# A change to a kernel

A Trainium2 kernel in raw Bass. Each change is traced through the code before it is run; then its result is given, and at the end why.

## The inputs

The reference program's inputs, by name, type and shape:

~~~text
x: float32 [8, 256, 1024]
itok_B_0_2: int32 [8]
itok_B_0_23: int32 [8]
L0_cond_W: float32 [1024, 1024]
L0_cond_lora_A: float32 [5, 1024, 32]
L0_cond_lora_B_w: float32 [1024, 32]
L1_cond_W: float32 [1024, 1024]
L1_cond_b: float32 [1024]
L1_cond_lora_As: float32 [32, 1024, 16]
L1_cond_lora_Bs: float32 [32, 16, 1024]
~~~

## The kernel

This version passes the check below. Parts that the changes do not touch are left out, as marked.

~~~python
import itertools
from contextlib import ExitStack
import concourse.bass as bass
from concourse import mybir
ACT = mybir.ActivationFunctionType
ALU = mybir.AluOpType
F32 = mybir.dt.float32
F32R = mybir.dt.float32r
T = 512
NK = 8
NO = 8
R = 32
NB = 8
NRAW = 2
LOAD_RATE = 300.0
SLOW = 1.08
WARM = 8
S0, S1 = 16.0 / 32.0, 32.0 / 16.0
PASSES = ((0, 0), (0, 1), (1, 0))
ORDER = (("A11", "B11"), ("A12", "B21"), ("S1", "T1"), ("S4", "B22"), ("S2", "T2"), ("S3", "T3"), ("A22", "T4"))
class Token:
    def __init__(self):
# ... lines 23 to 27 left out
        self.lane, self.waits, self.emit, self.token, self.took = lane, waits, emit, token, took
# ... lines 29 to 31 left out
    def __init__(self):
        self.jobs = []
# ... lines 34 to 93 left out
def bass_blocks(nc, x, labels, w0, a0, b0, w1, bias, a1, b1, out):
    ctx = ExitStack()
    with ctx:
        def sb(name, shape, dt, where=None):
            return (where or ctx).enter_context(nc.sbuf_tensor(name, shape, dt))
        def sem(name):
            return ctx.enter_context(nc.semaphore(name))
        wb = {n: sb("w_" + n, [128, 4, 512], F32) for n in ("A11", "A12", "A21", "B11", "B12", "B21", "B22")}
        bstk_home = ExitStack()
        wb["A22"] = sb("w_A22", [128, 4, 512], F32, bstk_home)
        bstk_home.close()
        bstk = [sb(f"bstk{n}", [128, 1024], F32R) for n in range(2)]
        mb = {n: sb("m_" + n, [128, 4, 512], F32) for n in ("11", "12", "21", "22")}
        small = ExitStack()
        a1hl = sb("a1hl", [128, NK, 2, 128], F32R, small)
# ... lines 109 to 115 left out
        ar = [[sb(f"ar{h}{j}", [128, 4, 4, 128], F32R) for j in "hl"] for h in range(2)]
        br = [sb(f"br{j}", [128, NB, 512], F32R) for j in "hl"]
        side = [sb(f"side{j}", [128, 2, 512], F32R) for j in "hl"]
        astk = sb("astk", [128, 2, NK, 128], F32R)
        ctile = sb("ctile", [128, NK, 128], F32)
        fsrc = sb("fsrc", [128, 128], F32R)
        fstk = sb("fstk", [128, 2, 128], F32R)
        dstk = sb("dstk", [128, 1024], F32R)
        temps = ExitStack()
        dtmp = [sb(f"dtmp{n}", [R, 512], F32, temps) for n in range(3)]
        ones = sb("ones", [128, 128], F32, temps)
        ftmp = sb("ftmp", [R, 256], F32, temps)
        temps.close()
        pstk = [[sb(f"pstk{n}{l}", [128, T], F32R) for l in range(2)] for n in range(2)]
        raw = [sb(f"raw{n}", [128, 512], F32) for n in range(NRAW)]
        eye = sb("eye", [128, 128], F32)
        bias_t = sb("bias_t", [128, NO], F32)
        label_t = sb("label_t", [1, 16], mybir.dt.int32)
        ps = [ctx.enter_context(nc.psum_tensor(f"ps{i}", [128, 512], F32)) for i in range(8)]
        s_pe, s_act, s_dve, s_pool = sem("s_pe"), sem("s_act"), sem("s_dve"), sem("s_pool")
# ... lines 136 to 140 left out
        counts, tokens, label = {}, {}, {}
        plan = Plan()
        def tk(*name):
            return tokens.setdefault(name, Token())
        def alias(name, other):
            tokens[name] = tk(*other)
        def act(waits, emit, token, took):
            plan.put("act", waits, emit, token, took)
        def dve(waits, emit, token, took):
            plan.put("dve", waits, emit, token, took)
        def pool(waits, emit, token, took):
            plan.put("pool", waits, emit, token, took)
        def transfer(waits, pairs, s, token, kb, numbers=(), top=0, count=1):
            def emit(eng):
                for i in numbers:
                    if i not in label:
                        label[i] = eng.value_load(label_t[:, i:i + 1], min_val=0, max_val=top)
                for dst, src in pairs():
                    eng.dma_start(dst, src).then_inc(s, 16)
            plan.put("sp", list(waits) + ([tk("labels")] if numbers else []), emit, token, 0.45 * count)
            plan.jobs[-1].kb = kb
            counts[s] = counts.get(s, 0) + 16 * count
            token.sem, token.value = s, counts[s]
        bank_free = {}
        def pe(out_ap, lhs, rhs, start, waits=(), name=None):
            n = 1
            for s in rhs.shape[1:]:
                n *= s
            plan.put("pe", waits, (out_ap, lhs, rhs, start), tk(*name) if name else Token(), max(n / 2400 + 0.0133, 0.107))
            plan.jobs[-1].named = bool(name)
        def take(bank):
            return bank_free.pop(bank, [])
        tk("warm").made, tk("warm").end = True, 4.0
        dve([], lambda e: e.memset(fstk[:, :, :].bitcast(F32), 0.0), tk("fzero"), 0.3)
        dve([], lambda e: e.memset(ones[:, :], 1.0), tk("ones"), 0.2)
        pool([tk("ones")], lambda e: e.affine_select(
            eye[:, :], ones[:, :], [[-1, 128]], ALU.is_equal, 0.0, base=0, channel_multiplier=1), tk("eye"), 0.4)
        dve([], lambda e: e.memset(astk[:, :, :, 64:128].bitcast(F32), 0.0), tk("zero"), 0.9)
        transfer([], lambda: [(bias_t[:, :], bias)], s_bias, tk("bias"), 4)
        where = {}
        def split(waits, spare, src, hi, lo, h, l, wide=1, scale=1.0):
            act(waits + spare, lambda e: e.activation(hi, src, ACT.Copy, scale=scale), h, 0.2 + 0.43 * wide)
            dve([h], lambda e: e.tensor_tensor(lo, src, hi.bitcast(F32), ALU.subtract), l, 0.15 + 0.54 * wide)
# ... lines 184 to 194 left out
        def slot(n, k):
            return (4 * n + k) % NB
# ... lines 197 to 203 left out
        def b_tile(n, k, j):
            return br[j][:, slot(n, k), :]
        PAIRS = ((0, 1), (2, 3))
        def split_operands(n, groups=PAIRS):
            for ks in groups:
                split_b(n, ks)
                split_a(n, ks)
        def combine(stage, name, one, other, op, place, spare, groups=PAIRS):
# ... lines 212 to 222 left out
        def xbank(stage, i):
            return 4 * (stage % 2) + i
        def ybank(stage, i):
            return 4 - 4 * (stage % 2) + i
        def bank_of(n, i):
            stage, p = n // 7, n % 7
            if p in (0, 4, 5, 6):
                return xbank(stage, i)
            turn = ((0, 1, 1, 0) if p == 1 else (1, 0, 1, 0)) if stage == 0 else (1, 3, 1, 3) if p == 2 else (0, 1, 3, 2)
            return ybank(stage, turn[i])
        def step(n, i, k, end=None, passes=PASSES, cols=slice(0, 512), other=None, more=()):
            p, bank = n % 7, bank_of(n, i) if other is None else other
            fresh = p < 4 or other is not None
            for a, b in passes:
                begins = k == 0 and (a, b) == (0, 0)
                waits = [tk("A", a, n, k), tk("B", b, n, k)]
                if (n, k, a, b) == (0, 0, 0, 0):
                    waits = [tk("Ac", 0, 0), tk("B", 0, 0, 0), tk("Bc", 0, 0)] if i == 0 else waits
                if begins:
                    waits = (take(bank) if fresh else [tk("kept", n - 4 if p == 4 else n - 1, i)]) + waits
                    waits = waits + list(more)
                last_one = (a, b) == (1, 0)
                name = end if last_one and end else ("Bk", n, k) if last_one and i == 3 and n else None
                pe(ps[bank][:, cols], ar[n % 2][a][:, i, k, :], b_tile(n, k, b)[:, cols], begins and fresh, waits, name)
        def tile(n, i, keep_it=False, since=0):
            for k in range(since, 4):
                step(n, i, k, ("P", n, i) if k == 3 else None)
            if i == 3:
                alias(("Bk", n, 3), ("P", n, 3))
            if keep_it:
                kept(n, i, tk("P", n, i))
# ... lines 254 to 256 left out
        def kept(n, i, done, half=None):
            stage, p, bank = n // 7, n % 7, bank_of(n, i)
            cols = slice(0, 512) if half is None else slice(256 * half, 256 * half + 256)
            z = ps[bank][:, cols]
            token = tk("kept", n, i) if half is None else tk("kept", n, i, half)
            s1, s5, w = (where[b, stage][:, i, cols] for b in ("s1", "s5", "w"))
            def add(waits, dst, other, a):
                if stage == 0:
                    dve(waits, lambda e: e.tensor_tensor(dst, z, other, ALU.add), token, 0.72)
                else:
                    dve(waits + [tk("bias")], lambda e: e.scalar_tensor_tensor(
                        out=dst, in0=z, scalar=bias_t[:, 4 * a + i:4 * a + i + 1], in1=other, op0=ALU.add, op1=ALU.add), token, 0.76)
            def matrix(name):
                for s in (1, 2):
                    tokens["f", s, name, i] = token
            if p == 0:
                spare = {0: [], 1: small_done, 2: [tk("stored", 1, "s1", i, 0, 1)] if stage == 2 else []}[stage]
                act([done] + spare, lambda e: e.activation(s1, z, ACT.Copy), token, 0.65)
            elif p == 1:
                add([done, tk("kept", n - 1, i)], s1, s1, 0)
                bank_free[bank] = [token]
                if stage == 0:
                    matrix("A11")
                else:
                    store(stage, "s1", i, 0, 0, token, cols)
            elif p == 2:
                spare = {0: [], 1: small_done, 2: [tk("stored", 1, "s5", i, 1, 1)] if stage == 2 else []}[stage]
                act([done] + spare, lambda e: e.activation(s5, z, ACT.Copy), token, 0.65)
                bank_free[bank] = [token]
            elif p == 3:
                used = [tk("B", 1, n - 1, i), tk("f", stage, "T2", i)]
                dve([done, tk("kept", n - 1, i)] + used, lambda e: e.tensor_tensor(w, z, s5, ALU.add), token, 0.72)
                bank_free[bank] = [token]
            elif p == 4:
                add([done, tk("kept", n - 1, i)], w, w, 0)
                if stage == 0:
                    matrix("A21")
                else:
                    store(stage, "w", i, 1, 0, token, cols)
            elif p == 5:
                add([done] + ([tk("s5b", stage, i)] if stage else [tk("kept", n - 2, i)]), s5, s5, 1)
                if stage == 0:
                    matrix("A22")
                else:
                    store(stage, "s5", i, 1, 1, token, cols)
            else:
                if stage == 0:
                    act([done], lambda e: e.activation(mb["21"][:, i, :], z, ACT.Copy), token, 0.65)
                    matrix("A12")
                else:
                    act([done, tk("bias"), tk("stored", stage, "s1", i, 0, 0)], lambda e: e.activation(
                        s1, z, ACT.Identity, bias=bias_t[:, 4 + i:5 + i]), token, 0.7)
                    store(stage, "s1", i, 0, 1, token, cols)
                bank_free[bank] = [token]
        small_done = [tk("ctile", 0), tk("ctile", 1), tk("dn", 3), tk("sum", "d2")]
# ... lines 312 to 316 left out
        def sum_s1(stage):
            place = where[stage, "A21"]
            combine(stage, "S1", "A21", "A22", ALU.add, place, lambda k: [])
        def sum_s2_s4(stage):
            if stage == 0:
                old2, old4 = (lambda k: [tk("A", 1, 0, k)]), (lambda k: [tk("A", 1, 1, k)])
            else:
                old2 = lambda k: [tk("A", 1, 4, k), tk("f", 0, "S3", k), tk("f", 0, "S4", k)]
                old4 = lambda k: [tk("A", 1, 3, k)]
            combine(stage, "S2", "S1", "A11", ALU.subtract, wb["A11"], old2)
            combine(stage, "S4", "A12", "S2", ALU.subtract, wb["A12"], old4)
# ... lines 328 to 330 left out
        def sum_t1(stage, groups=PAIRS):
            old = {0: lambda k: [], 1: lambda k: small_done, 2: lambda k: [tk("stored", 1, "w", k, 1, 0)]}[stage]
            combine(stage, "T1", "B12", "B11", ALU.subtract, where["w", stage], old, groups)
# ... lines 334 to 336 left out
        def sum_t3(stage):
            combine(stage, "T3", "T2", "B11", ALU.subtract, where[stage, "B11"], lambda k: [tk("B", 1, 7 * stage, k)])
        def sum_t4(stage):
            combine(stage, "T4", "B21", "T2", ALU.subtract, where[stage, "B21"], lambda k: [tk("B", 1, 7 * stage + 1, k)])
# ... lines 341 to 350 left out
                dve([loaded, tk("eye")], lambda e: e.tensor_tensor(block, block, eye[:, :], ALU.add), tk("f", 0, name, k), 0.3)
        def first_tile(name, src, hi, lo):
            x = name[0]
            dve([tk("loaded", name, 0), tk("eye")], lambda e: e.tensor_tensor(
                hi[0], src[0], eye[:, :].unsqueeze(1), ALU.add), tk(x + "c", 0, 0), 0.3)
# ... lines 356 to 359 left out
        def corner_rest(ap):
            return ap[:, 0:1, :], ap[:, 1:4, :], ap
# ... lines 362 to 376 left out
        for name, hi, lo in (("B11", br[0][:, 0, :].rearrange("p (o c) -> p o c", o=4), br[1][:, 0, :].rearrange("p (o c) -> p o c", o=4)),
                             ("A11", ar[0][0][:, :, 0, :], ar[0][1][:, :, 0, :])):
# ... lines 379 to 395 left out
        def a1_part(h):
            return [a1s[j][:, 4 * h:4 * h + 4, :].rearrange("p k (s r) -> p s k r", s=8) for j in range(2)]
# ... lines 398 to 407 left out
        def down(bank, n, h, start, end, more=()):
            for k in range(4):
                for j in range(2):
                    first = k == 0 and j == 0
                    name = end if (k, j) == (3, 1) else ("Bk", n, k) if n == 0 and j == 1 else None
                    pe(ps[bank][:, :], b0s[:, 4 * h + k, :, :].rearrange("p q r -> p (q r)"), b_tile(n, k, j), first and start,
                       (take(bank) if first and start else list(more) if first else []) + [tk("b0l"), tk("B", j, n, k)], name)
        def across(bank, h, moving, marks, start, ks, end):
            rows = 4 * (h > 0)
            for k, a, b in [(k, 0, b) for k in ks for b in range(2)] + [(k, 1, 0) for k in ks]:
                first = (k, a, b) == (0, 0, 0)
                pe(ps[bank][:, :], a1s[a][:, rows + k, :], moving(k, b), first and start,
                   (take(bank) if first and start else []) + [tk("a1", a, h)] + marks(k, b),
                   end if (k, a) == (ks[-1], 1) else None)
        def left_ring(n):
            return (lambda k, j: ar[n % 2][j][:, :, k, :]), (lambda k, j: [tk("A", j, n, k)])
        def rows_sum(bank, done, cols, dst, name, spare):
            act([done] + spare, lambda e: e.activation(dtmp[0][:, cols], ps[bank][R:2 * R, cols], ACT.Copy), tk("t", *name), 0.6)
            dve([tk("t", *name)], lambda e: e.tensor_tensor(dst, ps[bank][0:R, cols], dtmp[0][:, cols], ALU.add), tk("sum", *name), 0.7)
        def four_rows(src, dst, ready, name):
            for q in (0, 1, 3):
                act([ready], lambda e, q=q: e.activation(dst[q * R:(q + 1) * R, :], src, ACT.Copy, scale=S0), tk("four", q, *name), 0.65)
            dve([tk("four", 0, *name)], lambda e: e.scalar_tensor_tensor(
                out=dst[2 * R:3 * R, :], in0=src, scalar=S0, in1=dst[0:R, :].bitcast(F32), op0=ALU.mult, op1=ALU.subtract), tk("four", 2, *name), 0.7)
        def four_done(*name):
            return [tk("four", q, *name) for q in range(4)]
        def ct_turn(bank, done, half):
            dve([done], lambda e: e.transpose(ct[half][:, :], ps[bank][:, :]), tk("blocks", half), 0.72)
            bank_free[bank] = [tk("blocks", half)]
            views = [ct[half][32 * c:32 * c + 32, :].rearrange("p (k q r) -> p k q r", k=4, q=4) for c in range(4)]
            transfer([tk("blocks", half)], lambda: [
                (ctile[32 * q:32 * q + 32, 4 * half:4 * half + 4, 32 * c:32 * c + 32], views[c][:, :, q, :])
                for c in range(4) for q in range(4)], s_ct[half], tk("ctile", half), 8, count=16)
        Y = [ybank(0, i) for i in range(4)]
# ... lines 442 to 459 left out
        rows_sum(Y[0], tk("fd"), slice(0, 256), ftmp[:, :], ("fhl",), [tk("sum", "e")])
        bank_free[Y[0]] = [tk("sum", "fhl")]
        dve([tk("sum", "fhl")], lambda e: e.tensor_tensor(ftmp[:, 0:128], ftmp[:, 0:128], ftmp[:, 128:256], ALU.add), tk("sum", "f"), 0.3)
        four_rows(ftmp[:, 0:128], fsrc, tk("sum", "f"), ("f",))
        sum_s1(0)
        sum_t1(0)
        down(Y[3], 1, 1, False, ("dn", 1), [tk("sum", "e")])
        across(Y[2], 1, *left_ring(1), False, range(4), ("ct", 0, 1))
        rows_sum(Y[3], tk("dn", 1), slice(0, 512), dtmp[2][:, :], ("d", 0), [tk("sum", "e"), tk("sum", "fhl")])
        bank_free[Y[3]] = [tk("sum", "d", 0)]
        four_rows(dtmp[2][:, :], dstk[:, 0:512], tk("sum", "d", 0), ("d", 0))
        ct_turn(Y[2], tk("ct", 0, 1), 0)
        gap = a1raw[:, :, 4:8, :]
        dve([tk("a1", 1, 0), tk("a1", 1, 1)], lambda e: e.tensor_tensor(gap, gap, a1raw[:, :, 0:4, :], ALU.subtract), tk("gap"), 0.72)
# ... lines 474 to 478 left out
        side_tiles(0, "A22", (0, 1), [])
# ... lines 480 to 484 left out
        def side_across(ks):
            across(Y[3], 2, lambda k, j: side[j][:, k % 2, :], lambda k, j: [tk("side", j, 0, k)], False, ks, ("sx", ks[-1]))
        side_across((0, 1))
        side_tiles(0, "A22", (2, 3), [tk("sx", 1)])
# ... lines 489 to 493 left out
        ct_turn(Y[3], tk("sx", 3), 1)
        tile(3, 1, True)
        down(Y[2], 3, 1, False, ("dn", 3))
        rows_sum(Y[2], tk("dn", 3), slice(0, 512), dtmp[2][:, :], ("d2",), four_done("d", 0) + [tk("sum", "d", 0)])
        bank_free[Y[2]] = [tk("sum", "d2")]
        dve([tk("sum", "d2")], lambda e: e.tensor_tensor(dtmp[2][:, :], dtmp[2][:, :], dtmp[1][:, :], ALU.add), tk("sum", "d", 1), 0.7)
        four_rows(dtmp[2][:, :], dstk[:, 512:1024], tk("sum", "d", 1), ("d", 1))
        tile(3, 2, True)
        tile(3, 3, True)
        sum_t3(0)
# ... lines 504 to 506 left out
        def load_x(stage, name):
            old = took_by[name]
            place = where[stage - 1, old]
            where[stage, name] = place
            home = [h for h in wb if wb[h] is place][0]
            b, c = int(name[1]) - 1, int(name[2]) - 1
            n = 7 * (stage - 1)
            for k in range(4):
                spare = {"B12": [tk("B", 1, n + 4, k), tk("f", stage - 1, "T3", k), tk("f", stage - 1, "T4", k)],
                         "B22": [tk("B", 1, n + 3, k), tk("f", stage - 1, "T2", k)],
                         "B11": [tk("B", 1, n + 5, k)], "B21": [tk("B", 1, n + 6, k)]}[old]
                transfer(spare, lambda k=k: [(place[:, k, :], x[2 * (stage - 1) + c, 4 * b + k])], s_tile[home, k],
                         tk("f", stage, name, k), 256)
        n_raw = [0]
        raw_free = [[]] * NRAW
        def load_raw(parts, count, name, numbers, top):
            s = n_raw[0] % NRAW
            n_raw[0] += 1
            transfer(raw_free[s], lambda: parts(raw[s]), s_raw[s], tk("raw", *name), 256, numbers, top, count)
            return s
        def load_a0(c):
            def parts(s):
                view = s[:, :].rearrange("p (b f) -> p b f", b=2)
                return [(view[:, b], a0[bass.ds(label[2 * c + b], 1)].rearrange("s p f -> (s p) f")) for b in range(2)]
            s = load_raw(parts, 2, ("a0", c), (2 * c, 2 * c + 1), 4)
            src = raw[s][:, :].rearrange("p (m r) -> p m r", r=R)
            view = astk[:, :, :, :].rearrange("p b k f -> p (b k) f")
            spare = [tk("zero")] + ([tk("la", c - 1)] if c else [])
            split([tk("raw", "a0", c)], spare, src, view[:, :, 0:R], view[:, :, R:2 * R], tk("ah", c), tk("al", c))
            raw_free[s] = [tk("al", c)]
            for b in range(2):
                src = ctile[:, :, 16 * (2 * c + b):16 * (2 * c + b) + 16]
                hi, lo = (astk[:, b, :, 64 + R * j + 16 * b:80 + R * j + 16 * b] for j in range(2))
                split([tk("ctile", 0), tk("ctile", 1)], spare, src, hi, lo, tk("ach", c, b), tk("ac", c, b), 0.25)
            spare = [tk("lf", c - 1)] if c else [tk("warm")]
            for b in range(2):
                src = fsrc[:, 16 * (2 * c + b):16 * (2 * c + b) + 16]
                dst = fstk[:, b, 64 + 16 * b:80 + 16 * b]
                pool(four_done("f") + spare, lambda e, dst=dst, src=src: e.tensor_copy(dst, src), tk("fc", c, b), 0.3)
        def load_b1(c):
            for h in range(2):
                def parts(s, h=h):
                    found = []
                    for b in range(2):
                        src = b1[bass.ds(label[8 + 2 * c + b], 1), h].rearrange("s r f -> (s r) f")
                        found += [(s[q * R + b * 16:q * R + b * 16 + 16, :], src) for q in range(4)]
                    return found
                s = load_raw(parts, 8, ("b1", c, h), (8 + 2 * c, 9 + 2 * c), 31)
                if c < 2:
                    spare = [t for k in range(4) for t in (tk("A", 1, 6, k), tk("f", 0, "S3", k), tk("f", 0, "S1", k), tk("side", 1, 0, k))]
                else:
                    spare = [tk("z", 1, "21" if c == 2 else "22", 3)]
                hi = bstk[c % 2][:, 512 * h:512 * (h + 1)]
                lo = bstk[c % 2][2 * R:3 * R, 512 * h:512 * (h + 1)]
                act([tk("raw", "b1", c, h)] + spare, lambda e, hi=hi, s=s: e.activation(hi, raw[s][:, :], ACT.Copy, scale=S1), tk("bh", c, h), 0.65)
                dve([tk("bh", c, h)], lambda e, lo=lo, s=s: e.scalar_tensor_tensor(
                    out=lo, in0=raw[s][2 * R:3 * R, :], scalar=S1, in1=lo.bitcast(F32), op0=ALU.mult, op1=ALU.subtract), tk("bl", c, h), 0.7)
                raw_free[s] = [tk("bl", c, h)]
        def low_a(c, bank, ks, moving, marks):
            for k in ks:
                for j in range(2):
                    for b in range(2):
                        first, end = (k, j, b) == (0, 0, 0), (k, j, b) == (NK - 1, 1, 1)
                        cols = slice(256 * b, 256 * b + 256)
                        ready = [tk(m, c) for m in ("ah", "al")] + [tk(m, c, s) for m in ("ach", "ac") for s in range(2)]
                        pe(ps[bank][:, cols], astk[:, b, k, :], moving(k, j)[:, cols], first,
                           (take(bank) + ready if first else []) + marks(k, j),
                           ("la", c) if end else ("lk", c, k) if (j, b) == (1, 1) else None)
        def low_rows(c, l, done, bank):
            dst, q = pstk[c % 2][l], 2 * l
            spare = [tk("z", 1, "21" if c == 2 else "22", 3)] if c >= 2 else four_done("d", 1) + four_done("f") + [tk("sum", "d", 1)]
            g = [ps[bank][(q + n) * R:(q + n + 1) * R, :] for n in range(2)]
            act([done] + spare, lambda e: e.activation(dst[0:R, :], g[0], ACT.Copy), tk("p", 0, l, c), 0.6)
            act([done] + spare, lambda e: e.activation(dst[2 * R:3 * R, :], g[0], ACT.Copy), tk("p", 2, l, c), 0.6)
            dve([done] + spare, lambda e: e.tensor_copy(dst[3 * R:4 * R, :], g[1]), tk("p", 3, l, c), 0.6)
            dve([tk("p", 0, l, c), tk("p", 2, l, c)], lambda e: e.tensor_tensor(
                dst[R:2 * R, :], g[0], dst[0:R, :].bitcast(F32), ALU.subtract), tk("p", 1, l, c), 0.7)
        def rows_done(l, c):
            return [tk("p", q, l, c) for q in range(4)]
        def low_f(c, bank):
            for b in range(2):
                cols = slice(256 * b, 256 * b + 256)
                pe(ps[bank][:, cols], fstk[:, b, :], pstk[c % 2][0][:, cols], False,
                   [tk("fc", c, 0), tk("fc", c, 1)] + rows_done(0, c), ("lf", c) if b == 1 else None)
            low_rows(c, 1, tk("lf", c), bank)
            bank_free[bank] = rows_done(1, c)
        def low_b(stage, c, a, i, bank, start, name, after=()):
            o, chunk = 4 * a + i, 2 * (stage - 1) + c
            pe(ps[bank][:, :], dstk[:, 128 * o:128 * (o + 1)], pstk[c][0][:, :], start,
               (take(bank) if start else list(after)) + four_done("d", a) + rows_done(0, chunk))
            pe(ps[bank][:, :], bstk[c][:, 128 * o:128 * (o + 1)], pstk[c][1][:, :], False,
               rows_done(1, chunk) + [tk("bh", chunk, a), tk("bl", chunk, a)], name)
        def x_ring(n, base):
            return (lambda k, j: b_tile(n, k - base, j)), (lambda k, j: [tk("B", j, n, k - base)])
        def x_side(stage):
            return (lambda k, j: side[j][:, k % 2, :]), (lambda k, j: [tk("side", j, stage, k)])
        last_halves = [slice(0, 256), slice(256, 512)]
        def last_sum():
            bank = xbank(2, 3)
            act([tk("z", 2, "21", 3), tk("bias"), tk("stored", 2, "s1", 3, 0, 0)], lambda e: e.activation(
                keep["s1"][:, 3, last_halves[1]], ps[bank][:, last_halves[1]], ACT.Identity, bias=bias_t[:, 7:8]), tk("last_sum"), 0.45)
# ... lines 608 to 621 left out
        def run_stage(stage):
# ... lines 623 to 630 left out
            tile(n, 3, True)
            split_operands(n + 1)
            low_a(c0, y[2], range(4, 8), *x_ring(n + 1, 4))
            low_rows(c0, 0, tk("la", c0), y[2])
            tile(n + 1, 0)
            if stage == 1:
                sum_s2_s4(1)
# ... lines 638 to 640 left out
            tile(n + 1, 1, since=3)
            load_a0(c1)
            tile(n + 1, 2)
            for two in PAIRS:
                if two == (2, 3):
                    tile(n + 1, 3)
                for i in two:
                    low_b(stage, 0, 0, i, bank_of(n + 1, i), False, ("z", stage, "11", i))
                    kept(n + 1, i, tk("z", stage, "11", i))
            split_operands(n + 2)
            tile(n + 2, 0, True)
            low_a(c1, y[2], (0, 1), *x_side(stage))
            side_tiles(stage, "B12", (2, 3), [tk("lk", c1, 1)])
# ... lines 654 to 657 left out
            tile(n + 2, 3, True)
            split_operands(n + 3)
            low_a(c1, y[2], range(4, 8), *x_ring(n + 3, 4))
            low_rows(c1, 0, tk("la", c1), y[2])
            tile(n + 3, 0)
            sum_t3(stage)
            if stage == 1:
# ... lines 665 to 670 left out
                load_a0(c1 + 1)
            sum_t4(stage)
            tile(n + 3, 2)
            for two in PAIRS:
                if two == (2, 3):
                    tile(n + 3, 3)
                for i in two:
                    low_b(stage, 1, 0, i, bank_of(n + 3, i), False, ("z", stage, "12", i))
                    kept(n + 3, i, tk("z", stage, "12", i))
            split_operands(n + 4)
            tile(n + 4, 0, True)
            for i, bank in enumerate((y[1], y[3], y[2], y[0])):
                low_b(stage, 1, 1, i, bank, True, ("z", stage, "22", i))
                s5 = keep["s5"][:, i, :]
                dve([tk("z", stage, "22", i), tk("kept", n + 3, i)], lambda e, s5=s5, bank=bank: e.tensor_tensor(
                    s5, ps[bank][:, :], s5, ALU.add), tk("s5b", stage, i), 0.72)
                bank_free[bank] = [tk("s5b", stage, i)]
            if stage == 1:
                load_b1(3)
            for i in range(1, 4):
                tile(n + 4, i, True)
            split_operands(n + 5)
# ... lines 693 to 701 left out
                sum_t1(stage + 1)
            for i in range(3 if last else 4):
                tile(n + 6, i)
                low_b(stage, 0, 1, i, xbank(stage, i), False, ("z", stage, "21", i))
                if last and i == 1:
                    low_b(stage, 0, 1, 3, xbank(stage, 3), False, ("z", stage, "21", 3), [tk("kept", n + 5, 3)])
                    last_sum()
                kept(n + 6, i, tk("z", stage, "21", i))
            if last:
                last_tile(n + 6, y[0])
            if not last:
                load_b1(2)
                split_operands(n + 7)
        split_operands(4)
        for i in range(4):
# ... lines 717 to 723 left out
        load_x(1, "B12")
        load_x(1, "B22")
        load_a0(0)
        load_b1(0)
        sum_s1(1)
        sum_t1(1)
        for i in range(4):
            tile(6, i, True)
        load_b1(1)
        split_operands(7)
        for name in ("S1", "S2", "S3", "S4"):
            where[2, name] = {"S1": mb["12"], "S2": wb["A11"], "S3": wb["A21"], "S4": wb["A12"]}[name]
# ... lines 736 to 745 left out
        tk("warm").sem, tk("warm").value = s_pe, count
# ... lines 747 to 788 left out
def kernel(x, itok_B_0_2, itok_B_0_23, L0_cond_W, L0_cond_lora_A, L0_cond_lora_B_w,
# ... lines 790 to 793 left out
    def down(a, r):
        a = np.asarray(a)
        n = a.shape[0]
        return np.ascontiguousarray(a.reshape(n, NK, 128, r).transpose(0, 2, 1, 3)).reshape(n, 128, NK * r)
# ... lines 798 to 811 left out
    args = {n: nc.dram_tensor(f"in_{n}", a.shape, mybir.dt.from_np(a.dtype), kind="ExternalInput").ap()
            for n, a in arrays.items()}
    out = nc.dram_tensor("out_z", (4, NO, 128, T), F32, kind="ExternalOutput").ap()
# ... lines 815 to 819 left out
~~~

## The check

Each version is built for the chip and then run in the instruction-level simulator with its race detector on. The run must end, and the outputs must be finite and agree with the reference within bounds. A version can fail by a data race, a semaphore race, a deadlock, NaN or inf, wrong values, a read of memory that it has not written, or a refusal by the build. The simulator fills memory that was never written with NaN and refuses most reads of bytes that still belong to an earlier tile.

## Change 1, to the kernel above

~~~diff
--- before.py
+++ after.py
@@ -99,10 +99,13 @@
         def sem(name):
             return ctx.enter_context(nc.semaphore(name))
         wb = {n: sb("w_" + n, [128, 4, 512], F32) for n in ("A11", "A12", "A21", "B11", "B12", "B21", "B22")}
-        bstk_home = ExitStack()
-        wb["A22"] = sb("w_A22", [128, 4, 512], F32, bstk_home)
-        bstk_home.close()
-        bstk = [sb(f"bstk{n}", [128, 1024], F32R) for n in range(2)]
+        a22_home = ExitStack()
+        wb["A22"] = sb("w_A22", [128, 4, 512], F32, a22_home)
+        a22_home.close()
+        pstk = [[sb(f"pstk{n}{l}", [128, T], F32R) for l in range(2)] for n in range(2)]
+        stk = [sb(f"stk{b}", [128, 1024], F32R) for b in range(2)]
+        dl4 = sb("dl4", [128, 2, 128], F32R)
+        mask = sb("mask", [128, 2], F32)
         mb = {n: sb("m_" + n, [128, 4, 512], F32) for n in ("11", "12", "21", "22")}
         small = ExitStack()
         a1hl = sb("a1hl", [128, NK, 2, 128], F32R, small)
@@ -116,17 +119,15 @@
         ar = [[sb(f"ar{h}{j}", [128, 4, 4, 128], F32R) for j in "hl"] for h in range(2)]
         br = [sb(f"br{j}", [128, NB, 512], F32R) for j in "hl"]
         side = [sb(f"side{j}", [128, 2, 512], F32R) for j in "hl"]
-        astk = sb("astk", [128, 2, NK, 128], F32R)
         ctile = sb("ctile", [128, NK, 128], F32)
         fsrc = sb("fsrc", [128, 128], F32R)
         fstk = sb("fstk", [128, 2, 128], F32R)
-        dstk = sb("dstk", [128, 1024], F32R)
         temps = ExitStack()
         dtmp = [sb(f"dtmp{n}", [R, 512], F32, temps) for n in range(3)]
         ones = sb("ones", [128, 128], F32, temps)
         ftmp = sb("ftmp", [R, 256], F32, temps)
         temps.close()
-        pstk = [[sb(f"pstk{n}{l}", [128, T], F32R) for l in range(2)] for n in range(2)]
+        astk = sb("astk", [128, 2, NK, 128], F32R)
         raw = [sb(f"raw{n}", [128, 512], F32) for n in range(NRAW)]
         eye = sb("eye", [128, 128], F32)
         bias_t = sb("bias_t", [128, NO], F32)
@@ -162,6 +163,7 @@
             counts[s] = counts.get(s, 0) + 16 * count
             token.sem, token.value = s, counts[s]
         bank_free = {}
+        opened = set()
         def pe(out_ap, lhs, rhs, start, waits=(), name=None):
             n = 1
             for s in rhs.shape[1:]:
@@ -175,7 +177,11 @@
         dve([], lambda e: e.memset(ones[:, :], 1.0), tk("ones"), 0.2)
         pool([tk("ones")], lambda e: e.affine_select(
             eye[:, :], ones[:, :], [[-1, 128]], ALU.is_equal, 0.0, base=0, channel_multiplier=1), tk("eye"), 0.4)
-        dve([], lambda e: e.memset(astk[:, :, :, 64:128].bitcast(F32), 0.0), tk("zero"), 0.9)
+        dve([], lambda e: e.memset(mask[:, :], -1.0), tk("minus"), 0.1)
+        pool([tk("minus")], lambda e: e.affine_select(
+            mask[:, 0:1], mask[:, 0:1], [[0, 1]], ALU.is_ge, 0.0, base=-80, channel_multiplier=1), tk("mask", 0), 0.3)
+        pool([tk("minus")], lambda e: e.affine_select(
+            mask[:, 1:2], mask[:, 1:2], [[0, 1]], ALU.is_ge, 0.0, base=79, channel_multiplier=-1), tk("mask", 1), 0.3)
         transfer([], lambda: [(bias_t[:, :], bias)], s_bias, tk("bias"), 4)
         where = {}
         def split(waits, spare, src, hi, lo, h, l, wide=1, scale=1.0):
@@ -238,12 +244,13 @@
                 waits = [tk("A", a, n, k), tk("B", b, n, k)]
                 if (n, k, a, b) == (0, 0, 0, 0):
                     waits = [tk("Ac", 0, 0), tk("B", 0, 0, 0), tk("Bc", 0, 0)] if i == 0 else waits
-                if begins:
+                if begins and (n, i) not in opened:
                     waits = (take(bank) if fresh else [tk("kept", n - 4 if p == 4 else n - 1, i)]) + waits
                     waits = waits + list(more)
                 last_one = (a, b) == (1, 0)
                 name = end if last_one and end else ("Bk", n, k) if last_one and i == 3 and n else None
-                pe(ps[bank][:, cols], ar[n % 2][a][:, i, k, :], b_tile(n, k, b)[:, cols], begins and fresh, waits, name)
+                pe(ps[bank][:, cols], ar[n % 2][a][:, i, k, :], b_tile(n, k, b)[:, cols],
+                   begins and fresh and (n, i) not in opened, waits, name)
         def tile(n, i, keep_it=False, since=0):
             for k in range(since, 4):
                 step(n, i, k, ("P", n, i) if k == 3 else None)
@@ -424,13 +431,27 @@
         def rows_sum(bank, done, cols, dst, name, spare):
             act([done] + spare, lambda e: e.activation(dtmp[0][:, cols], ps[bank][R:2 * R, cols], ACT.Copy), tk("t", *name), 0.6)
             dve([tk("t", *name)], lambda e: e.tensor_tensor(dst, ps[bank][0:R, cols], dtmp[0][:, cols], ALU.add), tk("sum", *name), 0.7)
-        def four_rows(src, dst, ready, name):
-            for q in (0, 1, 3):
-                act([ready], lambda e, q=q: e.activation(dst[q * R:(q + 1) * R, :], src, ACT.Copy, scale=S0), tk("four", q, *name), 0.65)
-            dve([tk("four", 0, *name)], lambda e: e.scalar_tensor_tensor(
-                out=dst[2 * R:3 * R, :], in0=src, scalar=S0, in1=dst[0:R, :].bitcast(F32), op0=ALU.mult, op1=ALU.subtract), tk("four", 2, *name), 0.7)
-        def four_done(*name):
-            return [tk("four", q, *name) for q in range(4)]
+        def f_rows(src, dst, ready):
+            for q in range(2):
+                act([ready], lambda e, q=q: e.activation(dst[q * R:(q + 1) * R, :], src, ACT.Copy, scale=S0 * S1), tk("frow", q), 0.3)
+            dve([tk("frow", 0)], lambda e: e.scalar_tensor_tensor(
+                out=dst[2 * R:3 * R, :], in0=src, scalar=S0 * S1, in1=dst[0:R, :].bitcast(F32), op0=ALU.mult, op1=ALU.subtract), tk("frow", 2), 0.3)
+        def f_done():
+            return [tk("frow", q) for q in range(3)]
+        def d_rows(src, a, ready):
+            cols = slice(512 * a, 512 * a + 512)
+            for b in range(2):
+                for g in range(2):
+                    act([ready], lambda e, b=b, g=g: e.activation(stk[b][g * R:(g + 1) * R, cols], src, ACT.Copy, scale=S0),
+                        tk("drow", b, g, a), 0.65)
+            for r in range(4):
+                part = slice(128 * r, 128 * r + 128)
+                high = stk[0][0:R, 512 * a + 128 * r:512 * a + 128 * r + 128]
+                dve([tk("drow", 0, 0, a)], lambda e, r=r, part=part, high=high: e.scalar_tensor_tensor(
+                    out=dl4[r * R:(r + 1) * R, a, :], in0=src[:, part], scalar=S0, in1=high.bitcast(F32), op0=ALU.mult, op1=ALU.subtract),
+                    tk("dl", r, a), 0.3)
+        def d_done(a):
+            return [tk("drow", b, g, a) for b in range(2) for g in range(2)] + [tk("dl", r, a) for r in range(4)]
         def ct_turn(bank, done, half):
             dve([done], lambda e: e.transpose(ct[half][:, :], ps[bank][:, :]), tk("blocks", half), 0.72)
             bank_free[bank] = [tk("blocks", half)]
@@ -460,14 +481,14 @@
         rows_sum(Y[0], tk("fd"), slice(0, 256), ftmp[:, :], ("fhl",), [tk("sum", "e")])
         bank_free[Y[0]] = [tk("sum", "fhl")]
         dve([tk("sum", "fhl")], lambda e: e.tensor_tensor(ftmp[:, 0:128], ftmp[:, 0:128], ftmp[:, 128:256], ALU.add), tk("sum", "f"), 0.3)
-        four_rows(ftmp[:, 0:128], fsrc, tk("sum", "f"), ("f",))
+        f_rows(ftmp[:, 0:128], fsrc, tk("sum", "f"))
         sum_s1(0)
         sum_t1(0)
         down(Y[3], 1, 1, False, ("dn", 1), [tk("sum", "e")])
         across(Y[2], 1, *left_ring(1), False, range(4), ("ct", 0, 1))
         rows_sum(Y[3], tk("dn", 1), slice(0, 512), dtmp[2][:, :], ("d", 0), [tk("sum", "e"), tk("sum", "fhl")])
         bank_free[Y[3]] = [tk("sum", "d", 0)]
-        four_rows(dtmp[2][:, :], dstk[:, 0:512], tk("sum", "d", 0), ("d", 0))
+        d_rows(dtmp[2][:, :], 0, tk("sum", "d", 0))
         ct_turn(Y[2], tk("ct", 0, 1), 0)
         gap = a1raw[:, :, 4:8, :]
         dve([tk("a1", 1, 0), tk("a1", 1, 1)], lambda e: e.tensor_tensor(gap, gap, a1raw[:, :, 0:4, :], ALU.subtract), tk("gap"), 0.72)
@@ -494,10 +515,10 @@
         ct_turn(Y[3], tk("sx", 3), 1)
         tile(3, 1, True)
         down(Y[2], 3, 1, False, ("dn", 3))
-        rows_sum(Y[2], tk("dn", 3), slice(0, 512), dtmp[2][:, :], ("d2",), four_done("d", 0) + [tk("sum", "d", 0)])
+        rows_sum(Y[2], tk("dn", 3), slice(0, 512), dtmp[2][:, :], ("d2",), d_done(0) + [tk("sum", "d", 0)])
         bank_free[Y[2]] = [tk("sum", "d2")]
         dve([tk("sum", "d2")], lambda e: e.tensor_tensor(dtmp[2][:, :], dtmp[2][:, :], dtmp[1][:, :], ALU.add), tk("sum", "d", 1), 0.7)
-        four_rows(dtmp[2][:, :], dstk[:, 512:1024], tk("sum", "d", 1), ("d", 1))
+        d_rows(dtmp[2][:, :], 1, tk("sum", "d", 1))
         tile(3, 2, True)
         tile(3, 3, True)
         sum_t3(0)
@@ -518,6 +539,8 @@
                 transfer(spare, lambda k=k: [(place[:, k, :], x[2 * (stage - 1) + c, 4 * b + k])], s_tile[home, k],
                          tk("f", stage, name, k), 256)
         n_raw = [0]
+        def a22_done():
+            return [t for k in range(4) for t in (tk("A", 1, 6, k), tk("f", 0, "S3", k), tk("f", 0, "S1", k), tk("side", 1, 0, k))]
         raw_free = [[]] * NRAW
         def load_raw(parts, count, name, numbers, top):
             s = n_raw[0] % NRAW
@@ -531,37 +554,38 @@
             s = load_raw(parts, 2, ("a0", c), (2 * c, 2 * c + 1), 4)
             src = raw[s][:, :].rearrange("p (m r) -> p m r", r=R)
             view = astk[:, :, :, :].rearrange("p b k f -> p (b k) f")
-            spare = [tk("zero")] + ([tk("la", c - 1)] if c else [])
+            spare = [tk("la", c - 1)] if c else d_done(1) + f_done() + [tk("sum", "d", 1), tk("eye")]
             split([tk("raw", "a0", c)], spare, src, view[:, :, 0:R], view[:, :, R:2 * R], tk("ah", c), tk("al", c))
             raw_free[s] = [tk("al", c)]
             for b in range(2):
                 src = ctile[:, :, 16 * (2 * c + b):16 * (2 * c + b) + 16]
-                hi, lo = (astk[:, b, :, 64 + R * j + 16 * b:80 + R * j + 16 * b] for j in range(2))
-                split([tk("ctile", 0), tk("ctile", 1)], spare, src, hi, lo, tk("ach", c, b), tk("ac", c, b), 0.25)
-            spare = [tk("lf", c - 1)] if c else [tk("warm")]
+                hi = astk[:, b, :, 64:112].rearrange("p k (n r) -> p k n r", n=3)
+                lo = astk[:, b, :, 112:128]
+                act([tk("ctile", 0), tk("ctile", 1)] + spare, lambda e, hi=hi, src=src: e.activation(
+                    hi, src.unsqueeze(2).to_broadcast([128, NK, 3, 16]), ACT.Copy, scale=S1), tk("ach", c, b), 0.5)
+                dve([tk("ach", c, b)], lambda e, hi=hi, lo=lo, src=src: e.scalar_tensor_tensor(
+                    out=lo, in0=src, scalar=S1, in1=hi[:, :, 0, :].bitcast(F32), op0=ALU.mult, op1=ALU.subtract), tk("ac", c, b), 0.3)
+            spare = [tk("lf", c - 1)] if c else [tk("fzero")]
             for b in range(2):
-                src = fsrc[:, 16 * (2 * c + b):16 * (2 * c + b) + 16]
-                dst = fstk[:, b, 64 + 16 * b:80 + 16 * b]
-                pool(four_done("f") + spare, lambda e, dst=dst, src=src: e.tensor_copy(dst, src), tk("fc", c, b), 0.3)
-        def load_b1(c):
-            for h in range(2):
-                def parts(s, h=h):
-                    found = []
-                    for b in range(2):
-                        src = b1[bass.ds(label[8 + 2 * c + b], 1), h].rearrange("s r f -> (s r) f")
-                        found += [(s[q * R + b * 16:q * R + b * 16 + 16, :], src) for q in range(4)]
-                    return found
-                s = load_raw(parts, 8, ("b1", c, h), (8 + 2 * c, 9 + 2 * c), 31)
-                if c < 2:
-                    spare = [t for k in range(4) for t in (tk("A", 1, 6, k), tk("f", 0, "S3", k), tk("f", 0, "S1", k), tk("side", 1, 0, k))]
-                else:
-                    spare = [tk("z", 1, "21" if c == 2 else "22", 3)]
-                hi = bstk[c % 2][:, 512 * h:512 * (h + 1)]
-                lo = bstk[c % 2][2 * R:3 * R, 512 * h:512 * (h + 1)]
-                act([tk("raw", "b1", c, h)] + spare, lambda e, hi=hi, s=s: e.activation(hi, raw[s][:, :], ACT.Copy, scale=S1), tk("bh", c, h), 0.65)
-                dve([tk("bh", c, h)], lambda e, lo=lo, s=s: e.scalar_tensor_tensor(
-                    out=lo, in0=raw[s][2 * R:3 * R, :], scalar=S1, in1=lo.bitcast(F32), op0=ALU.mult, op1=ALU.subtract), tk("bl", c, h), 0.7)
-                raw_free[s] = [tk("bl", c, h)]
+                src = fsrc[0:96, 16 * (2 * c + b):16 * (2 * c + b) + 16]
+                dst = fstk[0:96, b, 64:112].rearrange("p (n r) -> p n r", n=3)
+                pool(f_done() + spare, lambda e, dst=dst, src=src: e.tensor_copy(
+                    dst, src.unsqueeze(1).to_broadcast([96, 3, 16])), tk("fc", c, b), 0.4)
+        def load_b1(c, h, spare):
+            for b in range(2):
+                def parts(s, b=b):
+                    src = b1[bass.ds(label[8 + 2 * c + b], 1), h].rearrange("s r f -> (s r) f")
+                    return [(s[64 + 16 * q:80 + 16 * q, :], src) for q in range(4)]
+                s = load_raw(parts, 4, ("b1", c, b, h), (8 + 2 * c + b,), 31)
+                w = stk[b][:, 512 * h:512 * h + 512]
+                loaded = [tk("raw", "b1", c, b, h)]
+                act(loaded + spare, lambda e, w=w, s=s: e.activation(w[64:96, :], raw[s][64:96, :], ACT.Copy), tk("bh", c, b, h), 0.6)
+                act(loaded + spare, lambda e, w=w, s=s: e.activation(w[96:128, :], raw[s][96:128, :], ACT.Copy), tk("bq", c, b, h), 0.6)
+                dve([tk("bh", c, b, h), tk("mask", 0)], lambda e, w=w, s=s: e.scalar_tensor_tensor(
+                    out=raw[s][64:96, :], in0=w[64:96, :].bitcast(F32), scalar=mask[64:96, 0:1], in1=raw[s][64:96, :],
+                    op0=ALU.mult, op1=ALU.add), tk("bt", c, b, h), 0.7)
+                act([tk("bt", c, b, h)], lambda e, w=w, s=s: e.activation(w[64:96, :], raw[s][64:96, :], ACT.Copy), tk("bp", c, b, h), 0.6)
+                raw_free[s] = [tk("bp", c, b, h), tk("bq", c, b, h)]
         def low_a(c, bank, ks, moving, marks):
             for k in ks:
                 for j in range(2):
@@ -572,30 +596,46 @@
                         pe(ps[bank][:, cols], astk[:, b, k, :], moving(k, j)[:, cols], first,
                            (take(bank) + ready if first else []) + marks(k, j),
                            ("la", c) if end else ("lk", c, k) if (j, b) == (1, 1) else None)
-        def low_rows(c, l, done, bank):
-            dst, q = pstk[c % 2][l], 2 * l
-            spare = [tk("z", 1, "21" if c == 2 else "22", 3)] if c >= 2 else four_done("d", 1) + four_done("f") + [tk("sum", "d", 1)]
-            g = [ps[bank][(q + n) * R:(q + n + 1) * R, :] for n in range(2)]
-            act([done] + spare, lambda e: e.activation(dst[0:R, :], g[0], ACT.Copy), tk("p", 0, l, c), 0.6)
-            act([done] + spare, lambda e: e.activation(dst[2 * R:3 * R, :], g[0], ACT.Copy), tk("p", 2, l, c), 0.6)
-            dve([done] + spare, lambda e: e.tensor_copy(dst[3 * R:4 * R, :], g[1]), tk("p", 3, l, c), 0.6)
-            dve([tk("p", 0, l, c), tk("p", 2, l, c)], lambda e: e.tensor_tensor(
-                dst[R:2 * R, :], g[0], dst[0:R, :].bitcast(F32), ALU.subtract), tk("p", 1, l, c), 0.7)
-        def rows_done(l, c):
-            return [tk("p", q, l, c) for q in range(4)]
+        def low_rows(c, bank):
+            us, mst = pstk[c % 2]
+            first, rest = ps[bank][0:R, :], ps[bank][R:2 * R, :]
+            spare = [tk("z", 1, "21" if c == 2 else "22", 3)] if c >= 2 else a22_done()
+            done = [tk("la", c)] + spare
+            act(done, lambda e: e.activation(us[0:R, :], first, ACT.Copy), tk("u", 0, c), 0.6)
+            for q, to, name in ((2, us, "u"), (1, mst, "m"), (3, us, "u")):
+                act([tk("u", 0, c)], lambda e, q=q, to=to: e.activation(
+                    to[q * R:(q + 1) * R, :], us[0:R, :].bitcast(F32), ACT.Copy), tk(name, q, c), 0.6)
+            dve([tk("u", 0, c)], lambda e: e.tensor_tensor(
+                us[R:2 * R, :], first, us[0:R, :].bitcast(F32), ALU.subtract), tk("ut", c), 0.7)
+            dve([tk("ut", c)], lambda e: e.tensor_tensor(us[R:2 * R, :], rest, us[R:2 * R, :].bitcast(F32), ALU.add), tk("u", 1, c), 0.7)
+            act([tk("u", 1, c)], lambda e: e.activation(mst[0:R, :], us[R:2 * R, :].bitcast(F32), ACT.Copy), tk("m", 0, c), 0.6)
         def low_f(c, bank):
+            us, mst = pstk[c % 2]
             for b in range(2):
                 cols = slice(256 * b, 256 * b + 256)
-                pe(ps[bank][:, cols], fstk[:, b, :], pstk[c % 2][0][:, cols], False,
-                   [tk("fc", c, 0), tk("fc", c, 1)] + rows_done(0, c), ("lf", c) if b == 1 else None)
-            low_rows(c, 1, tk("lf", c), bank)
-            bank_free[bank] = rows_done(1, c)
-        def low_b(stage, c, a, i, bank, start, name, after=()):
+                pe(ps[bank][:, cols], fstk[0:96, b, :], us[0:96, cols], False,
+                   [tk("fc", c, 0), tk("fc", c, 1)] + [tk("u", q, c) for q in range(3)], ("lf", c) if b == 1 else None)
+            act([tk("lf", c)], lambda e: e.activation(mst[64:96, :], ps[bank][64:96, :], ACT.Copy), tk("m", 2, c), 0.6)
+            dve([tk("m", 2, c), tk("mask", 1)], lambda e: e.scalar_tensor_tensor(
+                out=mst[96:128, :], in0=mst[64:96, :].bitcast(F32), scalar=mask[64:96, 1:2], in1=ps[bank][96:128, :],
+                op0=ALU.mult, op1=ALU.add), tk("m", 3, c), 0.7)
+            bank_free[bank] = [tk("m", 3, c)]
+        def low_d(stage, c, a, banks, start, after=()):
+            chunk = 2 * (stage - 1) + c
+            us, mst = pstk[c]
+            for r, bank in enumerate(banks):
+                rows = slice(r * R, (r + 1) * R)
+                pe(ps[bank][:, :], dl4[rows, a, :], (mst if r == 1 else us)[rows, :], start[r],
+                   (take(bank) if start[r] else []) + list(after) + [tk("dl", r, a), tk("m", 1, chunk) if r == 1 else tk("u", r, chunk)])
+                plan.jobs[-1].took = 0.19
+        def low_b(stage, c, a, i, bank, name, after=()):
             o, chunk = 4 * a + i, 2 * (stage - 1) + c
-            pe(ps[bank][:, :], dstk[:, 128 * o:128 * (o + 1)], pstk[c][0][:, :], start,
-               (take(bank) if start else list(after)) + four_done("d", a) + rows_done(0, chunk))
-            pe(ps[bank][:, :], bstk[c][:, 128 * o:128 * (o + 1)], pstk[c][1][:, :], False,
-               rows_done(1, chunk) + [tk("bh", chunk, a), tk("bl", chunk, a)], name)
+            for b in range(2):
+                cols = slice(256 * b, 256 * b + 256)
+                ready = [tk("drow", b, g, a) for g in range(2)]
+                pe(ps[bank][:, cols], stk[b][:, 128 * o:128 * (o + 1)], pstk[c][1][:, cols], False,
+                   list(after) + ready + [tk("m", q, chunk) for q in range(4)] + [tk("bp", chunk, b, a), tk("bq", chunk, b, a)],
+                   name if b else None)
         def x_ring(n, base):
             return (lambda k, j: b_tile(n, k - base, j)), (lambda k, j: [tk("B", j, n, k - base)])
         def x_side(stage):
@@ -631,7 +671,7 @@
             tile(n, 3, True)
             split_operands(n + 1)
             low_a(c0, y[2], range(4, 8), *x_ring(n + 1, 4))
-            low_rows(c0, 0, tk("la", c0), y[2])
+            low_rows(c0, y[2])
             tile(n + 1, 0)
             if stage == 1:
                 sum_s2_s4(1)
@@ -641,12 +681,15 @@
             tile(n + 1, 1, since=3)
             load_a0(c1)
             tile(n + 1, 2)
+            low_d(stage, 0, 0, [bank_of(n + 1, i) for i in range(4)], (False, False, False, True))
+            opened.add((n + 1, 3))
             for two in PAIRS:
                 if two == (2, 3):
                     tile(n + 1, 3)
                 for i in two:
-                    low_b(stage, 0, 0, i, bank_of(n + 1, i), False, ("z", stage, "11", i))
+                    low_b(stage, 0, 0, i, bank_of(n + 1, i), ("z", stage, "11", i))
                     kept(n + 1, i, tk("z", stage, "11", i))
+            load_b1(c1, 0, [tk("z", stage, "11", 3)])
             split_operands(n + 2)
             tile(n + 2, 0, True)
             low_a(c1, y[2], (0, 1), *x_side(stage))
@@ -658,7 +701,7 @@
             tile(n + 2, 3, True)
             split_operands(n + 3)
             low_a(c1, y[2], range(4, 8), *x_ring(n + 3, 4))
-            low_rows(c1, 0, tk("la", c1), y[2])
+            low_rows(c1, y[2])
             tile(n + 3, 0)
             sum_t3(stage)
             if stage == 1:
@@ -671,22 +714,26 @@
                 load_a0(c1 + 1)
             sum_t4(stage)
             tile(n + 3, 2)
+            low_d(stage, 1, 0, [bank_of(n + 3, i) for i in range(4)], (False, False, False, True))
+            opened.add((n + 3, 3))
             for two in PAIRS:
                 if two == (2, 3):
                     tile(n + 3, 3)
                 for i in two:
-                    low_b(stage, 1, 0, i, bank_of(n + 3, i), False, ("z", stage, "12", i))
+                    low_b(stage, 1, 0, i, bank_of(n + 3, i), ("z", stage, "12", i))
                     kept(n + 3, i, tk("z", stage, "12", i))
+            if not last:
+                load_b1(c0 + 2, 0, [tk("z", stage, "12", 3)])
             split_operands(n + 4)
             tile(n + 4, 0, True)
+            low_d(stage, 1, 1, (y[1], y[3], y[2], y[0]), (True, True, True, True))
             for i, bank in enumerate((y[1], y[3], y[2], y[0])):
-                low_b(stage, 1, 1, i, bank, True, ("z", stage, "22", i))
+                low_b(stage, 1, 1, i, bank, ("z", stage, "22", i))
                 s5 = keep["s5"][:, i, :]
                 dve([tk("z", stage, "22", i), tk("kept", n + 3, i)], lambda e, s5=s5, bank=bank: e.tensor_tensor(
                     s5, ps[bank][:, :], s5, ALU.add), tk("s5b", stage, i), 0.72)
                 bank_free[bank] = [tk("s5b", stage, i)]
-            if stage == 1:
-                load_b1(3)
+            load_b1(c0, 1, [tk("z", stage, "22", 3)])
             for i in range(1, 4):
                 tile(n + 4, i, True)
             split_operands(n + 5)
@@ -702,15 +749,18 @@
                 sum_t1(stage + 1)
             for i in range(3 if last else 4):
                 tile(n + 6, i)
-                low_b(stage, 0, 1, i, xbank(stage, i), False, ("z", stage, "21", i))
+                if i == 0:
+                    low_d(stage, 0, 1, [xbank(stage, j) for j in range(4)], (False, False, False, False),
+                          [tk("kept", n + 5, j) for j in range(4)])
+                low_b(stage, 0, 1, i, xbank(stage, i), ("z", stage, "21", i))
                 if last and i == 1:
-                    low_b(stage, 0, 1, 3, xbank(stage, 3), False, ("z", stage, "21", 3), [tk("kept", n + 5, 3)])
+                    low_b(stage, 0, 1, 3, xbank(stage, 3), ("z", stage, "21", 3))
                     last_sum()
                 kept(n + 6, i, tk("z", stage, "21", i))
             if last:
                 last_tile(n + 6, y[0])
             if not last:
-                load_b1(2)
+                load_b1(c1 + 2, 1, [tk("z", stage, "21", 3)])
                 split_operands(n + 7)
         split_operands(4)
         for i in range(4):
@@ -724,12 +774,12 @@
         load_x(1, "B12")
         load_x(1, "B22")
         load_a0(0)
-        load_b1(0)
+        load_b1(0, 0, [])
         sum_s1(1)
         sum_t1(1)
         for i in range(4):
             tile(6, i, True)
-        load_b1(1)
+        load_b1(1, 1, [])
         split_operands(7)
         for name in ("S1", "S2", "S3", "S4"):
             where[2, name] = {"S1": mb["12"], "S2": wb["A11"], "S3": wb["A21"], "S4": wb["A12"]}[name]
~~~

### Trace

1. Hunks in order.
 - SBUF: `pstk` moves onto `w_A22`'s bytes; `stk`, `dl4`, `mask` are new; `bstk` and `dstk` go; `astk` moves onto `temps`.
 - `opened` changes the first step of a tile. The `astk` memset ("zero") is replaced by `mask` setup on DVE and Pool.
 - `f_rows`, `d_rows` replace `four_rows`.
 - `a22_done`; `load_a0` (triple copies, new spares, `warm` dropped); `load_b1(c, h, spare)`.
 - `low_rows`, `low_f`, `low_d`, `low_b` are rewritten. `run_stage` and the tail call them in new places.

2. Space and aliasing. `w_A22` takes 4*512*4 = 8192 bytes per partition; four `pstk` tiles take 4*2048 = 8192, so they cover it exactly and `stk` starts beyond. `temps` is 6144+512+1024 = 7680; `astk` is 2*8*128*4 = 8192 and reaches past it into fresh space. Old sum of the affected part: 8192+8192+4096+8192 = 28672. New: 8192+8192+1024+8+8192 = 25608. The total shrinks.

3. Is `pstk` written while A22 is still live? The first write of `us`, for c = 0 or 1, waits `a22_done()`: the same list of A22 readers (`A,1,6,k`, S3, S1, side) that guarded `bstk` before. Every other write to `us` or `mst` follows `("u",0,c)` through `tk("u", 0, c)`, `ut`, `u 1`, or `lf`. For c = 2 the spare is `z,1,"21",3`, the last stage-1 reader of `pstk[0]`; for c = 3 it is `z,1,"22",3`, the last of `pstk[1]`. Ordered.

4. Is `astk` written while `temps` is live? At c = 0 spare is `d_done(1) + f_done() + sum d 1 + eye`. `dtmp[2]` is read by `d_rows`, covered by drow and dl; `dtmp[0]` and `dtmp[1]` are last read by the sums before `sum d 1`; `ftmp` by the three `frow`; `ones` by `eye`. The DVE low parts wait the ACT high parts. Later chunks wait `la, c-1`. Among printed readers nothing is left uncovered; lines 442 to 459 are left out.

5. Dropping `tk("warm")` from the `fstk` write: is that write still ordered after the warm-up matmuls? The Pool copy waits `f_done()`, which follows `sum f`, `sum fhl` and the token `fd` of a PE matmul. The Trainium skill's TensorE page states that matmuls start and complete in program order, so once `fd` has been signalled the warm-up matmuls issued earlier are finished. `fzero` orders the memset. The dependency survives transitively. All printed uses of "zero" are gone.

6. Masks. `base=-80, channel_multiplier=1`, is_ge: partitions 80..127 keep -1, the rest 0. `base=79, -1`: partitions 0..79 keep -1. Both wait `minus`.
 `load_b1` loads four copies at 64, 80, 96, 112. `w[64:96]` = high; `raw[64:96] = w*mask + raw` leaves 64..79 unchanged and makes 80..95 the residual; the second copy gives high, low; `bq` gives high, high. DVE operands and the scalar all start at 64. The order bh, bt, bp is waited, and `raw_free` holds bp and bq. Each transfer list has 4 entries with `count` 4, so 64 increments match.

7. Is `low_f`'s data matching? `astk` 64:112 holds the high of C thrice, 112:128 the low. `fstk[0:96]` adds F in columns 64:112; `fsrc` rows 0..95 are hi, hi, lo against `us` rows hi, low, hi. All 96 rows are written (frow 0,1,2; u 0,1,2). Then `mst[64:96]` = rounded v twice; `mst[96:112]` = v minus it (scalar -1); `mst[112:128]` = the low product (scalar 0). Against `stk` rows hi, low, hi, hi the product is complete. F carries S0*S1 and C carries S1, with b1 unscaled, so the scale agrees. In the last instruction SBUF inputs `mst[64:96]` and `mask[64:96]` share a start; the other tensor is PSUM. Legal by the skill's VectorE page, which compares SBUF starts.

8. PSUM conflicts in `low_rows`. ACT reads `first`; DVE's `ut` waits `u 0`; the later ACT copies read `us`, not PSUM. `low_f` on PE waits u 0, 1, 2, hence all PSUM reads. `m 2` precedes `m 3`. No two engines meet in the bank.

9. U and D. `us[32:64]` = first - high + rest. `mst[0:64]` is low, high; `stk[b][0:64]` is high D twice. `dl4` row group r holds the low D of columns 128r..., times high U (`us`, or `mst[32:64]` for r = 1, since `us[32:64]` is low). Waits name u 0, m 1, u 2, u 3. Tiles at partitions 0, 32, 64, 96.
 Do different row tiles hit one bank? The skill's PSUM page warns of that. `bank_of(n+1, i)` for i = 0..3 is y[0], y[1], y[3], y[2]; the "22" and "21" lists are also distinct. The four small matmuls go to four banks.

10. Accumulation starts. At "11" tiles 0..2 were already opened, so False; r = 3 is True and takes bank y[2], whose `bank_free` is `m 3` from `low_f` (its call lies in left-out lines). `opened.add((n+1, 3))` precedes `tile(n+1, 3)`, so that tile's k = 0 neither takes nor starts again. The same holds for n+3. At "22" all four start True after `kept(n+3, i)` freed each bank, and `low_b` adds with False. At "21" none starts, and `low_d` waits `kept(n+5, j)` for all j; those need only PE work issued earlier. In the last stage `low_b(...,3)` without `after` follows that wait on the same queue.

11. `stk` turnover, one copy per (b, h). h = 0: chunk 0 used at "11"; chunk 1 loaded after `z 11 3`, used at "12"; chunk 2 after `z 1 12 3`; chunk 3 after stage 2's "11". h = 1: chunk 1 used at "22"; chunk 0 after `z 22 3`, used at "21"; chunk 3 after `z 21 3`; chunk 2 after stage 2's "22". Eight loads, each (c, h) once, and `low_b` waits bp and bq of its own chunk. Rows 0..63 are never rewritten.

12. Could a load block a queue? Raw slots alternate; the ACT copies wait a z token issued before them in the program, and that z needs an earlier (c, h). No cycle appears in the printed order; `rehearse` and `put` are left out.

13. Shapes: `src.unsqueeze(2).to_broadcast([128, NK, 3, 16])` matches `hi` [128, 8, 3, 16]; the low uses `hi[:, :, 0, :]`, [128, 8, 16]. Pool: [96, 3, 16] on both sides, in SBUF. Label indices reach 8+7 = 15 of 16.

14. Weighing. No fault followed from the printed lines. The riskiest access is the single-buffered rewrite of `stk` rows 64..127, closed by the `z` spares on the ACT copies; next is `pstk` over A22, closed by `a22_done()`. The remaining risk is in left-out lines. The forecast is a pass.

Verdict before the run: it passes the check (chance of passing: 82 in 100).

### Result

The version passed the check.

## Why change 1 passed

A near version failed with a data race:

~~~text
PsumBankConflict: PSUM bank conflict (core 0): DVE READ(ps2) and the earlier Activation READ(ps2) both use PSUM bank 2, partitions 0-31, and nothing orders them: the earlier instruction is Activation instruction #95 and engine DVE is only synchronized with Activation instructions through #92.
Prior Instruction I-793 : ACT Activation out=[dt.float32r@pstk00_set+49152:[[512, 32], [1, 512]]] in=[dt.float32@ps2_set:[[512, 32], [1, 512]], 0, 1, 0] func=ActivationFunctionType.Copy  update:S[s_act]++1
[cut]
~~~

From that version to this one:

~~~diff
--- before.py
+++ after.py
@@ -602,7 +602,8 @@
             spare = [tk("z", 1, "21" if c == 2 else "22", 3)] if c >= 2 else a22_done()
             done = [tk("la", c)] + spare
-            for q in (0, 2, 3):
-                act(done, lambda e, q=q: e.activation(us[q * R:(q + 1) * R, :], first, ACT.Copy), tk("u", q, c), 0.6)
-            act(done, lambda e: e.activation(mst[R:2 * R, :], first, ACT.Copy), tk("m", 1, c), 0.6)
+            act(done, lambda e: e.activation(us[0:R, :], first, ACT.Copy), tk("u", 0, c), 0.6)
+            for q, to, name in ((2, us, "u"), (1, mst, "m"), (3, us, "u")):
+                act([tk("u", 0, c)], lambda e, q=q, to=to: e.activation(
+                    to[q * R:(q + 1) * R, :], us[0:R, :].bitcast(F32), ACT.Copy), tk(name, q, c), 0.6)
             dve([tk("u", 0, c)], lambda e: e.tensor_tensor(
                 us[R:2 * R, :], first, us[0:R, :].bitcast(F32), ALU.subtract), tk("ut", c), 0.7)
@@ -619,5 +620,5 @@
                 out=mst[96:128, :], in0=mst[64:96, :].bitcast(F32), scalar=mask[64:96, 1:2], in1=ps[bank][96:128, :],
                 op0=ALU.mult, op1=ALU.add), tk("m", 3, c), 0.7)
-            bank_free[bank] = [tk("m", 3, c), tk("m", 1, c), tk("u", 3, c)]
+            bank_free[bank] = [tk("m", 3, c)]
         def low_d(stage, c, a, banks, start, after=()):
             chunk = 2 * (stage - 1) + c
~~~

The rewritten `low_rows` could most easily break where two engines read the same PSUM rows. `first` is `ps[bank][0:R, :]`, partitions 0-31. ACT reads it for `tk("u", 0, c)`. DVE then reads it for `tk("ut", c)`, waiting only on that token.

In the passing version this wait suffices. The three further ACT copies, into `us` twice and `mst` once, take `us[0:R, :]` from SBUF, so no later ACT instruction reads `first`.

In the near version these copies read `first` itself, with `done` as their only wait. The message shows it: the earlier ACT read of bank 2, partitions 0-31, writes `pstk00_set+49152`. At 512 elements a row that is partition 96, the copy with q = 3. DVE is synchronized only through #92, and that instruction is #95. The DVE side is cut off; it is likely the `tensor_tensor` that makes `ut`.

The deciding rule is in the message and on the Trainium skill's PSUM page: two engines may not use one bank and quadrant at once, reads against reads included. That page measured the ScalarE and VectorE read pair as an error on trn2; this kernel on a chip is not run.

In the kernel before the change, the DVE subtraction waited on both ACT reads of its rows, `tk("p", 0, l, c)` and `tk("p", 2, l, c)`.

The trace in hindsight. Step 8 decided it: "the later ACT copies read `us`, not PSUM" is exactly what the near version lacked; the wait of `ut` on `u 0` is in both versions.

Step 12 is false where it says "the ACT copies wait a z token": of the eight `load_b1` calls, `load_b1(0, 0, [])` and `load_b1(1, 1, [])` carry no z token, so six do. Step 4 is false where it has `dtmp[1]` last read before `sum d 1`: the instruction that makes `tk("sum", "d", 1)` reads `dtmp[1]` itself, and the spare names that token, so the conclusion holds. Step 1 calls `low_d` rewritten, but it is new. The sums of step 2 (28672, 25608, 7680) recount correctly.

Step 5 rested partly on unprinted lines, the warm-up matmuls and the producer of `fd`; step 10 on the unprinted `low_f` call; step 12 on `rehearse` and `put`. In the simulator, the pass settles those doubts and the single-buffered `stk` rewrite that step 14 ranked riskiest.

To carry over. When an edit fans one PSUM region out into several copies on one engine while another engine also reads it, check that every PSUM read of that bank and quadrant by the one engine is ordered against the other's, for instance by a wait, or that the extra copies read SBUF.
